# A change to a kernel

A Trainium2 kernel in raw Bass. Each change is traced through the code before it is run; then its result is given, and at the end why.

## The inputs

From the reference program:

~~~python
kernel_name = 'mk_perceiver_d4_seqx_r8_4cad73'
~~~

The reference program's inputs, by name, type and shape:

~~~text
x: float32 [4, 128, 128]
ctx_1024: float32 [4, 2048, 128]
mask_SxS2_bk1: bool [128, 2048]
L0_xattn_Wq: float32 [128, 128]
L0_xattn_bq: float32 [128]
L0_xattn_Wk: float32 [128, 128]
L0_xattn_bk: float32 [128]
L0_xattn_Wv: float32 [128, 128]
L0_xattn_bv: float32 [128]
L0_xattn_Wo: float32 [128, 128]
L0_xattn_bo: float32 [128]
L0_attn_ln_g: float32 [128]
L0_attn_ln_b: float32 [128]
L0_attn_w1_w: float32 [128, 128]
L0_attn_w1_b: float32 [128]
L0_attn_v1_w: float32 [128, 128]
L0_attn_v1_b: float32 [128]
L0_attn_w2_w: float32 [128, 128]
L0_attn_w2_b: float32 [128]
L0_attn_conv_w: float32 [128, 1, 3]
L0_attn_A_log: float32 [128, 16]
L0_attn_D_skip: float32 [128]
L0_attn_W_dt: float32 [128, 128]
L0_attn_b_dt: float32 [128]
L0_attn_W_B: float32 [128, 16]
L0_attn_W_C: float32 [128, 16]
L0_ffn_Wg: float32 [128, 8]
L0_ffn_W1: float32 [8, 128, 512]
L0_ffn_b1: float32 [8, 512]
L0_ffn_W2: float32 [8, 512, 128]
L0_ffn_b2: float32 [8, 128]
L1_xattn_Wq: float32 [128, 128]
L1_xattn_Wk: float32 [128, 128]
L1_xattn_Wv: float32 [128, 128]
L1_xattn_wq_h: float32 [128, 8]
L1_xattn_bq_h: float32 [8]
L1_xattn_wk_h: float32 [128, 8]
L1_xattn_bk_h: float32 [8]
L1_xattn_wv_h: float32 [128, 8]
L1_xattn_bv_h: float32 [8]
L1_xattn_Wo: float32 [128, 128]
L1_attn_Wqkv: float32 [128, 384]
L1_attn_bqkv: float32 [384]
L1_attn_Wproj: float32 [128, 128]
L1_attn_bproj: float32 [128]
L1_ffn_W_base: float32 [128, 128]
L1_ffn_b_base: float32 [128]
L1_ffn_W_enc: float32 [8, 128, 32]
L1_ffn_b_enc: float32 [8, 32]
L1_ffn_W_dec: float32 [8, 32, 128]
L1_ffn_b_dec: float32 [8, 128]
L1_ffn_W_down: float32 [8, 128, 64]
L1_ffn_b_down: float32 [8, 64]
L1_ffn_W_up: float32 [8, 64, 128]
L1_ffn_b_up: float32 [8, 128]
L1_ffn_connected_idx: int32 [8]
L2_xattn_Wq: float32 [128, 128]
L2_xattn_bq: float32 [128]
L2_xattn_Wk: float32 [128, 128]
L2_xattn_bk: float32 [128]
L2_xattn_Wv: float32 [128, 128]
L2_xattn_bv: float32 [128]
L2_attn_W_in: float32 [128, 128]
L2_attn_b_in: float32 [128]
L2_attn_B_mat: float32 [128, 16]
L2_attn_C_mat: float32 [16, 128]
L2_attn_W_B: float32 [128, 128]
L2_attn_b_B: float32 [128]
L2_attn_W_D: float32 [128, 128]
L2_attn_b_D: float32 [128]
L2_attn_W_out: float32 [128, 128]
L2_attn_b_out: float32 [128]
L2_attn_W_ig: float32 [128, 16]
L2_attn_b_ig: float32 [16]
L2_attn_W_fg: float32 [128, 16]
L2_attn_b_fg: float32 [16]
L2_attn_gamma: float32 [128]
L2_attn_beta: float32 [128]
L2_ffn_gate_w: float32 [16, 128]
L2_ffn_w1: float32 [16, 128, 512]
L2_ffn_w2: float32 [16, 512, 128]
L3_xattn_g_norm: float32 [128]
L3_xattn_null_kv: float32 [2, 64]
L3_xattn_Wq: float32 [128, 1024]
L3_xattn_Wkv: float32 [128, 2048]
L3_xattn_q_scale: float32 [64]
L3_xattn_k_scale: float32 [64]
L3_xattn_Wout: float32 [1024, 128]
L3_xattn_g_out: float32 [128]
L3_attn_Wq: float32 [128, 128]
L3_attn_Wk: float32 [128, 128]
L3_attn_Wv: float32 [128, 128]
L3_attn_Wfc: float32 [128, 128]
L3_attn_bfc: float32 [128]
L3_attn_gamma: float32 [128]
L3_attn_beta: float32 [128]
L3_ffn_input_ids: int32 [2, 64]
L3_ffn_gate_w: float32 [16, 128]
L3_ffn_gate_b: float32 [16]
L3_ffn_w13: float32 [16, 128, 128]
L3_ffn_w2: float32 [16, 128, 64]
L3_ffn_w13_s: float32 [128, 128]
L3_ffn_w2_s: float32 [128, 64]
~~~

## The kernel

This version passes the check below. Parts that the changes do not touch are left out, as marked.

~~~python
from contextlib import ExitStack
import concourse.bass as bass
import concourse.mybir as mybir
import numpy as np
F32 = mybir.dt.float32
I32 = mybir.dt.int32
U8 = mybir.dt.uint8
ALU = mybir.AluOpType
ACT = mybir.ActivationFunctionType
AX = mybir.AxisListType
P = 128
B = 4
T = B * P
S = 2048
# ... lines 15 to 17 left out
DH = 64
# ... lines 19 to 29 left out
    def sends(self, signal):
        self.made[signal] = self.made.get(signal, 0) + 1
        return 1
    def sent(self, signal):
        return self.made[signal]
    def due(self, signal, n=1, lag=0):
        self.seen[signal] = self.seen.get(signal, 0) + n
        value = self.seen[signal] - lag
        if isinstance(value, int) and value <= 0:
            return None
        return value * 16 if signal.startswith("dma_") else value
# ... lines 41 to 60 left out
def build(nc, d, cols, rows):
    with ExitStack() as ctx:
# ... lines 63 to 65 left out
        def sem(name):
            if name not in made:
                made[name] = ctx.enter_context(nc.semaphore(name))
            return made[name]
# ... lines 70 to 82 left out
        ACC = sb("ACC", [P, B, P])
# ... lines 84 to 90 left out
        WK = sb("WK", [P, H * DH])
# ... lines 92 to 96 left out
        PSUM = ctx.enter_context(nc.psum_tensor("PSUM", [P, 8, 512], F32))
        WC = CK[:, :, :].rearrange("p a b -> p (a b)")[:, 0:n_c]
        SPENT = WB[:, cols["l0a_w1"][1]:cols["l2f_WgT"][1]]
        SPARE = CK[:, :, :].rearrange("p a b -> p (a b)")[:, n_c:]
        def w(name, rows_=P):
            part, at, n = cols[name]
            return {"a": WA, "b": WB, "c": WC}[part][0:rows_, at:at + n]
# ... lines 104 to 106 left out
        def bank(k, rows_=P):
            return PSUM[0:rows_, k, :]
# ... lines 109 to 116 left out
        PE = Engine(nc.tensor)
        AC = Engine(nc.scalar)
        DV = Engine(nc.vector)
        PO = Engine(nc.gpsimd)
        mm, tp = nc.tensor.matmul, nc.tensor.transpose
        act, ve = nc.scalar.activation, nc.vector
# ... lines 123 to 194 left out
        LS = (SPARE[:, 0:2048], SPARE[:, 2048:4096])
        L9INV, OT8 = W8[:, 0:1024], W8[:, 1024:2048]
# ... lines 197 to 203 left out
        OAT = ACC
# ... lines 205 to 224 left out
        PICK2 = ARENA[0:16, 2048 + PAIRS * 3 * P:2048 + PAIRS * 3 * P + 16 * DH]
# ... lines 226 to 283 left out
        def _(gpsimd):
# ... lines 285 to 302 left out
            for half in range(2):
# ... lines 304 to 319 left out
            for t in range(TILES - 1):
# ... lines 321 to 324 left out
                nc.gpsimd.tensor_tensor(LS[b % 2], LS[b % 2], PR[:, t % 2, :], ALU.add)\
# ... lines 326 to 332 left out
        def _(scalar):
# ... lines 334 to 414 left out
            for half in range(2):
                if half:
                    nc.scalar.wait_ge(sem("l0a_scan"), AC.due("l0a_scan"))
                for n in range(8):
                    last = act(DA[:, n * 512:(n + 1) * 512], DT, ACT.Exp, scale=ANEG[:, half * 8 + n:half * 8 + n + 1])
# ... lines 420 to 524 left out
            def probs(t, half):
                nc.scalar.wait_ge(sem("l3x_scores_taken"), AC.due("l3x_scores_taken", n=2))
                p = PR[:, t % 2, half * 1024:(half + 1) * 1024]
                act(p, p, ACT.Exp, bias=SHIFT).then_inc(sem("l3x_probs"), AC.sends("l3x_probs"))
            def keep_contexts(b):
                nc.scalar.wait_ge(sem("l3x_values"), KEY_TILES * (b + 1))
                for half in range(2):
                    act(YT9[:, half * 1024:(half + 1) * 1024], PSUM[:, 4 + 2 * half:6 + 2 * half, :].rearrange("p c n -> p (c n)"),
                        ACT.Copy).then_inc(sem("l3x_contexts_kept"), AC.sends("l3x_contexts_kept"))
            def keep_values(b, first=0, last=2):
                if b:
                    nc.scalar.wait_ge(sem("l3x_out_kept"), b)
                for k in range(first, last):
                    nc.scalar.wait_ge(sem("l3x_o"), 2 * b + k + 1)
                    act(OT8[:, k * 512:(k + 1) * 512], bank(k if b < B - 1 else 2 + k), ACT.Copy)\
                        .then_inc(sem("l3x_o_kept"), AC.sends("l3x_o_kept"))
            probs(0, 0)
            probs(0, 1)
            for t in range(TILES):
# ... lines 544 to 548 left out
                if b >= 0 and k == SUMS_AT:
                    nc.scalar.wait_ge(sem("l3x_l"), b + 1)
                    act(L9INV, PSUM[:, 0:2, :].rearrange("p c n -> p (c n)"), ACT.Copy).then_inc(sem("l3x_l_kept"), AC.sends("l3x_l_kept"))
# ... lines 552 to 581 left out
        def _(vector):
# ... lines 583 to 585 left out
                last.then_inc(sem("dve_step"), DV.sends("dve_step"))
                nc.vector.wait_ge(sem("dve_step"), DV.sent("dve_step"))
                for b in range(B):
                    last = ve.bn_aggr(MV[:, b, :], ST[:, b, :])
                last.then_inc(sem("dve_step"), DV.sends("dve_step"))
                nc.vector.wait_ge(sem("dve_step"), DV.sent("dve_step"))
# ... lines 592 to 602 left out
                last.then_inc(sem("dve_step"), DV.sends("dve_step"))
                nc.vector.wait_ge(sem("dve_step"), DV.sent("dve_step"))
                for b in range(B):
                    last = ve.bn_aggr(MV[:, b, :], ST[:, b, :])
                last.then_inc(sem("dve_step"), DV.sends("dve_step"))
                nc.vector.wait_ge(sem("dve_step"), DV.sent("dve_step"))
                ve.tensor_scalar(VE[:, :], MV[:, :, 1], EPS, None, ALU.add).then_inc(sem("variance"), DV.sends("variance"))
                nc.vector.wait_ge(sem("rstd"), DV.due("rstd"))
                ve.tensor_copy(RFIRST[:, :], RSTD[:, :]).then_inc(sem("dve_step"), DV.sends("dve_step"))
                nc.vector.wait_ge(sem("dve_step"), DV.sent("dve_step"))
                ve.tensor_tensor(VE[:, :], MV[:, :, 1], RFIRST[:, :], ALU.mult).then_inc(sem("dve_step"), DV.sends("dve_step"))
                nc.vector.wait_ge(sem("dve_step"), DV.sent("dve_step"))
                ve.tensor_tensor(VE[:, :], VE[:, :], RFIRST[:, :], ALU.mult).then_inc(sem("dve_step"), DV.sends("dve_step"))
                nc.vector.wait_ge(sem("dve_step"), DV.sent("dve_step"))
                ve.tensor_scalar(VE[:, :], VE[:, :], EPS, None, ALU.add).then_inc(sem("variance"), DV.sends("variance"))
                nc.vector.wait_ge(sem("rstd"), DV.due("rstd"))
                ve.tensor_tensor(RFIRST[:, :], RFIRST[:, :], RSTD[:, :], ALU.mult).then_inc(sem("dve_step"), DV.sends("dve_step"))
                nc.vector.wait_ge(sem("dve_step"), DV.sent("dve_step"))
# ... lines 621 to 626 left out
                ve.tensor_tensor(X[:, :, :], X[:, :, :], over(bias_row, B), ALU.add).then_inc(sem("dve_step"), DV.sends("dve_step"))
                nc.vector.wait_ge(sem("dve_step"), DV.sent("dve_step"))
# ... lines 629 to 632 left out
            def core_dve(groups, causal=None):
# ... lines 634 to 643 left out
                        ve.tensor_tensor(sx, s, over(causal, 4), ALU.add).then_inc(sem("dve_step"), DV.sends("dve_step"))
                        nc.vector.wait_ge(sem("dve_step"), DV.sent("dve_step"))
                        ve.tensor_reduce(MX[:, g % 2, :], sx, AX.X, ALU.max).then_inc(sem("dve_step"), DV.sends("dve_step"))
                        nc.vector.wait_ge(sem("dve_step"), DV.sent("dve_step"))
# ... lines 648 to 650 left out
                        ve.tensor_reduce(MX[:, g % 2, :], s, AX.X, ALU.max).then_inc(sem("dve_step"), DV.sends("dve_step"))
                        nc.vector.wait_ge(sem("dve_step"), DV.sent("dve_step"))
# ... lines 653 to 665 left out
                ve.reciprocal(L_INV[:, 0:4 * groups], L_SUM[:, 0:4 * groups]).then_inc(sem("dve_step"), DV.sends("dve_step"))
                nc.vector.wait_ge(sem("dve_step"), DV.sent("dve_step"))
# ... lines 668 to 697 left out
                .then_inc(sem("dve_step"), DV.sends("dve_step"))
            nc.vector.wait_ge(sem("dve_step"), DV.sent("dve_step"))
            ve.scalar_tensor_tensor(out=conv, in0=CB[:, :, 1:P + 1], scalar=w("l0a_conv")[:, 1:2], in1=conv,
                                    op0=ALU.mult, op1=ALU.add).then_inc(sem("dve_step"), DV.sends("dve_step"))
            nc.vector.wait_ge(sem("dve_step"), DV.sent("dve_step"))
# ... lines 703 to 713 left out
                .then_inc(sem("dve_step"), DV.sends("dve_step"))
            nc.vector.wait_ge(sem("dve_step"), DV.sent("dve_step"))
# ... lines 716 to 719 left out
                .then_inc(sem("dve_step"), DV.sends("dve_step"))
            nc.vector.wait_ge(sem("dve_step"), DV.sent("dve_step"))
# ... lines 722 to 728 left out
            ve.tensor_tensor(DTU, DT, U, ALU.mult).then_inc(sem("dve_step"), DV.sends("dve_step"))
            nc.vector.wait_ge(sem("dve_step"), DV.sent("dve_step"))
            for half in range(2):
                for n in range(8):
                    nc.vector.wait_ge(sem("l0a_bc"), DV.due("l0a_bc"))
                    if half:
                        nc.vector.wait_ge(sem("l0a_added"), DV.due("l0a_added"))
                    ve.tensor_tensor(DBU[:, n * 512:(n + 1) * 512], bank(SPREAD_BANKS[(n + half * 16) % 6]), DTU, ALU.mult)\
# ... lines 737 to 741 left out
                for n in range(8):
                    nc.vector.wait_ge(sem("l0a_bc"), DV.due("l0a_bc"))
                    ve.tensor_tensor(DBU[:, n * 512:(n + 1) * 512], HS[:, n * 512:(n + 1) * 512],
                                     bank(SPREAD_BANKS[(n + 8 + half * 16) % 6]), ALU.mult)\
# ... lines 746 to 748 left out
                .then_inc(sem("dve_step"), DV.sends("dve_step"))
            nc.vector.wait_ge(sem("dve_step"), DV.sent("dve_step"))
# ... lines 751 to 756 left out
            ve.tensor_copy(LG[:, 0:32], PSUM[:, 5, 0:32]).then_inc(sem("dve_step"), DV.sends("dve_step"))
            nc.vector.wait_ge(sem("dve_step"), DV.sent("dve_step"))
# ... lines 759 to 762 left out
            last.then_inc(sem("dve_step"), DV.sends("dve_step"))
            nc.vector.wait_ge(sem("dve_step"), DV.sent("dve_step"))
# ... lines 765 to 768 left out
                .then_inc(sem("dve_step"), DV.sends("dve_step"))
            nc.vector.wait_ge(sem("dve_step"), DV.sent("dve_step"))
            nc.vector.wait_ge(sem("gate_exp"), DV.due("gate_exp"))
            ve.tensor_tensor(gx, gx, lg, ALU.mult).then_inc(sem("dve_step"), DV.sends("dve_step"))
            nc.vector.wait_ge(sem("dve_step"), DV.sent("dve_step"))
            ve.tensor_reduce(GS, gx, AX.X, ALU.add).then_inc(sem("dve_step"), DV.sends("dve_step"))
            nc.vector.wait_ge(sem("dve_step"), DV.sent("dve_step"))
            ve.reciprocal(GS, GS).then_inc(sem("dve_step"), DV.sends("dve_step"))
            nc.vector.wait_ge(sem("dve_step"), DV.sent("dve_step"))
# ... lines 778 to 780 left out
            ve.memset(EACC[:, :, :], 0.0).then_inc(sem("dve_step"), DV.sends("dve_step"))
            nc.vector.wait_ge(sem("dve_step"), DV.sent("dve_step"))
# ... lines 783 to 785 left out
                    ve.tensor_tensor(X[:, :, :], X[:, :, :], bank4(7), ALU.add).then_inc(sem("dve_step"), DV.sends("dve_step"))
                    nc.vector.wait_ge(sem("dve_step"), DV.sent("dve_step"))
# ... lines 788 to 797 left out
            ve.tensor_copy(NEG, MASK8[:, :]).then_inc(sem("dve_step"), DV.sends("dve_step"))
            nc.vector.wait_ge(sem("dve_step"), DV.sent("dve_step"))
            ve.tensor_scalar(KEEP, NEG, -1.0, 1.0, ALU.mult, ALU.add).then_inc(sem("dve_step"), DV.sends("dve_step"))
            nc.vector.wait_ge(sem("dve_step"), DV.sent("dve_step"))
            ve.tensor_scalar(NEG, NEG, MASKED, None, ALU.mult).then_inc(sem("dve_step"), DV.sends("dve_step"))
# ... lines 803 to 822 left out
            ve.reciprocal(LINV, LSUM).then_inc(sem("dve_step"), DV.sends("dve_step"))
# ... lines 824 to 926 left out
            ve.reciprocal(LINV, LSUM).then_inc(sem("dve_step"), DV.sends("dve_step"))
# ... lines 928 to 965 left out
            def block9_scales_dve():
# ... lines 967 to 972 left out
                ve.tensor_scalar(SCRC, SCRC, 8.0, None, ALU.mult).then_inc(sem("dve_step"), DV.sends("dve_step"))
                nc.vector.wait_ge(sem("dve_step"), DV.sent("dve_step"))
                ve.tensor_reduce(TOP, SCR, AX.X, ALU.max).then_inc(sem("dve_step"), DV.sends("dve_step"))
                nc.vector.wait_ge(sem("dve_step"), DV.sent("dve_step"))
                ve.tensor_reduce(LOW, SCR, AX.X, ALU.min).then_inc(sem("dve_step"), DV.sends("dve_step"))
                nc.vector.wait_ge(sem("dve_step"), DV.sent("dve_step"))
                ve.scalar_tensor_tensor(out=TOP, in0=LOW, scalar=-1.0, in1=TOP, op0=ALU.mult, op1=ALU.max)\
                    .then_inc(sem("dve_step"), DV.sends("dve_step"))
                nc.vector.wait_ge(sem("dve_step"), DV.sent("dve_step"))
                ve.tensor_scalar(SHIFT, TOP, -1.0, SAFE_EXPONENT, ALU.mult, ALU.add).then_inc(sem("dve_step"), DV.sends("dve_step"))
                nc.vector.wait_ge(sem("dve_step"), DV.sent("dve_step"))
                ve.tensor_scalar(SHIFT, SHIFT, 0.0, None, ALU.min).then_inc(sem("l3x_scales"), DV.sends("l3x_scales"))
                nc.vector.wait_ge(sem("l3x_scales"), DV.sent("l3x_scales"))
                ve.tensor_tensor(NKH, row("l3x_nk"), row("l3x_nk"), ALU.mult).then_inc(sem("dve_step"), DV.sends("dve_step"))
                nc.vector.wait_ge(sem("dve_step"), DV.sent("dve_step"))
                ve.tensor_reduce(NSS, NKH, AX.X, ALU.add).then_inc(sem("dve_step"), DV.sends("dve_step"))
                nc.vector.wait_ge(sem("dve_step"), DV.sent("dve_step"))
                ve.tensor_scalar(NSS, NSS, 1e-24, None, ALU.max).then_inc(sem("l3x_null_square"), DV.sends("l3x_null_square"))
                nc.vector.wait_ge(sem("l3x_null_square"), DV.sent("l3x_null_square"))
                nc.vector.wait_ge(sem("key_norms"), DV.due("key_norms"))
                ve.reciprocal(RK[:, :, :], RK[:, :, :]).then_inc(sem("dve_step"), DV.sends("dve_step"))
                nc.vector.wait_ge(sem("dve_step"), DV.sent("dve_step"))
                nc.vector.wait_ge(sem("l3x_null_rnorm"), DV.due("l3x_null_rnorm"))
                ve.tensor_scalar(NKC, w("l3x_nkc"), NSS, None, ALU.mult).then_inc(sem("dve_step"), DV.sends("dve_step"))
                nc.vector.wait_ge(sem("dve_step"), DV.sent("dve_step"))
                ve.tensor_copy(NKH[:, 0:32], NKC.broadcast_to([P, 32])).then_inc(sem("l3x_null_key"), DV.sends("l3x_null_key"))
                nc.vector.wait_ge(sem("l3x_null_key"), DV.sent("l3x_null_key"))
            norm_dve(X)
            nc.vector.wait_ge(sem("logits"), DV.due("logits"))
            lp = PSUM[:, 5, 0:B * 16].rearrange("p (b e) -> p b e", b=B)
            lg = LG.rearrange("p (b e) -> p b e", b=B)
            gx = GX.rearrange("p (b e) -> p b e", b=B)
            ve.tensor_reduce(GS, lp, AX.X, ALU.max).then_inc(sem("dve_step"), DV.sends("dve_step"))
            nc.vector.wait_ge(sem("dve_step"), DV.sent("dve_step"))
            ve.tensor_tensor(lg, lp, each(GS, 16), ALU.is_equal).then_inc(sem("l2f_onehot"), DV.sends("l2f_onehot"))
            nc.vector.wait_ge(sem("l2f_onehot"), DV.sent("l2f_onehot"))
            ve.tensor_tensor(gx, lp, each(GS, 16), ALU.subtract).then_inc(sem("gate_shifted"), DV.sends("gate_shifted"))
            nc.vector.wait_ge(sem("gate_shifted"), DV.sent("gate_shifted"))
            nc.vector.wait_ge(sem("l2f_places"), DV.due("l2f_places"))
            ve.tensor_tensor(GATE, PSUM[:, 6, 0:B * 16], LG, ALU.mult).then_inc(sem("dve_step"), DV.sends("dve_step"))
            nc.vector.wait_ge(sem("dve_step"), DV.sent("dve_step"))
            slots = row("iota")[:, 1:CAPACITY + 1]
            ve.tensor_tensor(PLACED.rearrange("p (a c) -> p a c", c=CAPACITY), each(GATE, CAPACITY),
                             over(slots, B * 16), ALU.is_equal)\
                .then_inc(sem("l2f_onehot"), DV.sends("l2f_onehot"))
            nc.vector.wait_ge(sem("l2f_onehot"), DV.sent("l2f_onehot"))
            nc.vector.wait_ge(sem("gate_exp"), DV.due("gate_exp"))
            ve.tensor_reduce(GS, gx, AX.X, ALU.add).then_inc(sem("dve_step"), DV.sends("dve_step"))
            nc.vector.wait_ge(sem("dve_step"), DV.sent("dve_step"))
            ve.reciprocal(GS, GS).then_inc(sem("dve_step"), DV.sends("dve_step"))
            nc.vector.wait_ge(sem("dve_step"), DV.sent("dve_step"))
            block9_scales_dve()
            nc.vector.wait_ge(sem("l2f_part_kept"), DV.due("l2f_part_kept", n=2))
            for g in range(PAIRS8):
                due = DV.due("l2f_combined", lag=2)
                if due is not None:
                    nc.vector.wait_ge(sem("l2f_combined"), due)
                for i in range(2):
                    nc.vector.wait_ge(sem("l2f_turned"), DV.due("l2f_turned"))
                    ve.tensor_copy(PLACED_T[:, 2 * (g % 2) + i, :], bank(1 + i, CAPACITY))\
                        .then_inc(sem("l2f_turned_kept"), DV.sends("l2f_turned_kept"))
            nc.vector.wait_ge(sem("l2f_combined"), DV.due("l2f_combined", n=0))
            for b in range(B):
                last = ve.scalar_tensor_tensor(out=X[:, b, :], in0=PSUM[:, 7, b * P:(b + 1) * P], scalar=GS[:, b:b + 1],
                                               in1=X[:, b, :], op0=ALU.mult, op1=ALU.add)
            last.then_inc(sem("x_ready"), DV.sends("x_ready"))
            nc.vector.wait_ge(sem("x_ready"), DV.sent("x_ready"))
            norm_twice_dve()
            q4 = QN.rearrange("p b (h e) -> p b h e", h=H)
            for b in range(B):
                nc.vector.wait_ge(sem("l3x_squares"), DV.due("l3x_squares"))
                ve.tensor_reduce(QSS[:, b * H:(b + 1) * H], Q2[:, b % 2, :].rearrange("p (h e) -> p h e", h=H),
                                 AX.X, ALU.add)\
                    .then_inc(sem("l3x_squares_summed"), DV.sends("l3x_squares_summed"))
            nc.vector.wait_ge(sem("l3x_squares_summed"), DV.sent("l3x_squares_summed"))
            ve.tensor_scalar(QSS, QSS, 1e-24, None, ALU.max).then_inc(sem("l3x_squares_ready"), DV.sends("l3x_squares_ready"))
            nc.vector.wait_ge(sem("l3x_squares_ready"), DV.sent("l3x_squares_ready"))
            nc.vector.wait_ge(sem("l3x_norms"), DV.due("l3x_norms"))
            ve.reciprocal(QSS, QSS).then_inc(sem("dve_step"), DV.sends("dve_step"))
            nc.vector.wait_ge(sem("dve_step"), DV.sent("dve_step"))
# ... lines 1053 to 1059 stand in the diff
                    nc.vector.wait_ge(sem("l3x_scores"), 2 * t + q // 2 + 1)
                if q == 0:
                    if t >= 2:
                        nc.vector.wait_ge(sem("l3x_values"), t - 1)
                        nc.vector.wait_ge(sem("l3x_summed"), t - 1)
                r, i = q // 2, q % 2
                rk = RK[:, t // 4, :].rearrange("p (t j x) -> p t j x", t=4, j=4)[:, t % 4, :, 2 * r + i]
                ve.tensor_tensor(PR[:, k, q * 512:(q + 1) * 512].rearrange("p (j n) -> p j n", j=4),
                                 bank(q).rearrange("p (j n) -> p j n", j=4), each(rk, P), ALU.mult)\
                    .then_inc(sem("l3x_scores_taken"), DV.sends("l3x_scores_taken"))
            def begin_sums(b):
                if b >= 2:
                    nc.vector.wait_ge(sem("l3x_l"), b - 1)
                ve.tensor_scalar(LS[b % 2], PN, w("l3x_first")[:, b:b + 1], None, ALU.mult)\
                    .then_inc(sem("l3x_l_begun"), DV.sends("l3x_l_begun"))
            def invert_sums(b, k):
                if k == 0:
                    nc.vector.wait_ge(sem("l3x_l_kept"), b + 1)
                ve.reciprocal(L9INV[:, k * 256:(k + 1) * 256], L9INV[:, k * 256:(k + 1) * 256])\
                    .then_inc(sem("dve_step"), DV.sends("dve_step"))
            def scale_out(b):
                nc.vector.wait_ge(sem("dve_step"), DV.sent("dve_step"))
                nc.vector.wait_ge(sem("l3x_o_kept"), 2 * b + 2)
                ve.tensor_tensor(OT8, OT8, L9INV, ALU.mult).then_inc(sem("l3x_o_ready"), DV.sends("l3x_o_ready"))
# ... lines 1084 to 1094 stand in the diff
                ve.tensor_copy(OAT[:, b, :], PSUM[:, 0 if b < B - 1 else 4, 0:P]).then_inc(sem("l3x_out_kept"), DV.sends("l3x_out_kept"))
            nc.vector.wait_ge(sem("l3x_null"), DV.due("l3x_null"))
            begin_sums(0)
            for q in range(4):
                scale(0, q)
            for t in range(TILES):
                more = t + 1 < TILES
                begins = more and (t + 1) % KEY_TILES == 0
                b, k = t // KEY_TILES - 1, t % KEY_TILES
                if more:
                    for q in range(4):
                        scale(t + 1, q)
                if begins:
                    begin_sums((t + 1) // KEY_TILES)
                if b >= 0 and 1 <= k <= 4:
                    invert_sums(b, k - 1)
                if b >= 0 and k == 5:
                    scale_out(b)
                if b >= 0 and k == OUT_AT:
                    finish_out(b)
            finish_last()
            finish_out(B - 1)
            nc.vector.wait_ge(sem("l3x_out_kept"), DV.sent("l3x_out_kept"))
            norm_dve(OAT, turned=False)
            ve.tensor_tensor(ACC[:, :, :], HN[:, :, :], over(row("l3x_go"), B), ALU.mult)\
                .then_inc(sem("dve_step"), DV.sends("dve_step"))
            nc.vector.wait_ge(sem("dve_step"), DV.sent("dve_step"))
            ve.tensor_tensor(X[:, :, :], X[:, :, :], ACC[:, :, :], ALU.add).then_inc(sem("x_ready"), DV.sends("x_ready"))
            nc.vector.wait_ge(sem("x_ready"), DV.sent("x_ready"))
            norm_dve(X)
            lift_dve(row("l3a_bfc"))
            nc.vector.wait_ge(sem("v_rows"), DV.due("v_rows"))
            ve.tensor_copy(V3, bank4(7)).then_inc(sem("v_kept"), DV.sends("v_kept"))
            nc.vector.wait_ge(sem("v_kept"), DV.sent("v_kept"))
            core_dve(1, w("causal"))
            nc.vector.wait_ge(sem("values_summed"), DV.due("values_summed"))
            ve.tensor_tensor(ACC[:, :, :], bank4(6), each(L_INV[:, 0:B], P), ALU.mult)\
                .then_inc(sem("dve_step"), DV.sends("dve_step"))
            nc.vector.wait_ge(sem("dve_step"), DV.sent("dve_step"))
            ve.tensor_tensor(ACC[:, :, :], ACC[:, :, :], V3, ALU.add).then_inc(sem("dve_step"), DV.sends("dve_step"))
            nc.vector.wait_ge(sem("dve_step"), DV.sent("dve_step"))
            norm_dve(ACC)
            tail_dve()
            norm_dve(X)
            nc.vector.wait_ge(sem("l3f_scores"), DV.due("l3f_scores"))
            lg = LG.rearrange("p (b e) -> p b e", b=B)
            gx = GX.rearrange("p (b e) -> p b e", b=B)
            ve.tensor_scalar(LG, LG, 0.5, 0.5, ALU.mult, ALU.add).then_inc(sem("dve_step"), DV.sends("dve_step"))
            nc.vector.wait_ge(sem("dve_step"), DV.sent("dve_step"))
            ve.tensor_tensor(gx, lg, over(row("l3f_gb"), B), ALU.add).then_inc(sem("dve_step"), DV.sends("dve_step"))
            nc.vector.wait_ge(sem("dve_step"), DV.sent("dve_step"))
            for b in range(B):
                last = ve.max(M8[:, b, :], gx[:, b, :])
            last.then_inc(sem("dve_step"), DV.sends("dve_step"))
            nc.vector.wait_ge(sem("dve_step"), DV.sent("dve_step"))
            ve.tensor_tensor(gx, gx, M8[:, :, 3:4].broadcast_to([P, B, 16]), ALU.is_ge)\
                .then_inc(sem("dve_step"), DV.sends("dve_step"))
            nc.vector.wait_ge(sem("dve_step"), DV.sent("dve_step"))
            ve.tensor_tensor(lg, lg, gx, ALU.mult).then_inc(sem("dve_step"), DV.sends("dve_step"))
            nc.vector.wait_ge(sem("dve_step"), DV.sent("dve_step"))
            ve.tensor_reduce(GS, lg, AX.X, ALU.add).then_inc(sem("dve_step"), DV.sends("dve_step"))
            nc.vector.wait_ge(sem("dve_step"), DV.sent("dve_step"))
            ve.reciprocal(GS, GS).then_inc(sem("dve_step"), DV.sends("dve_step"))
            nc.vector.wait_ge(sem("dve_step"), DV.sent("dve_step"))
            ve.tensor_scalar(GS, GS, 2.5 * 0.5, None, ALU.mult).then_inc(sem("dve_step"), DV.sends("dve_step"))
            nc.vector.wait_ge(sem("dve_step"), DV.sent("dve_step"))
            ve.tensor_tensor(GATE.rearrange("p (b e) -> p b e", b=B), lg, each(GS, 16), ALU.mult)\
                .then_inc(sem("gates_ready"), DV.sends("gates_ready"))
            nc.vector.wait_ge(sem("gates_ready"), DV.sent("gates_ready"))
            for p in range(PAIRS):
                k = p % 2
                nc.vector.wait_ge(sem("l3f_tanh"), DV.due("l3f_tanh"))
                due = DV.due("l3f_down", lag=2)
                if due is not None:
                    nc.vector.wait_ge(sem("l3f_down"), due)
                ve.scalar_tensor_tensor(out=HP[:, k, :], in0=TG[:, k, :], scalar=1.0, in1=bank(1 + 2 * k),
                                        op0=ALU.add, op1=ALU.mult)\
                    .then_inc(sem("dve_step"), DV.sends("dve_step"))
                nc.vector.wait_ge(sem("dve_step"), DV.sent("dve_step"))
                if p < PAIRS - 1:
                    ve.tensor_tensor(HP[:, k, :], HP[:, k, :], bank(2 + 2 * k), ALU.mult).then_inc(sem("dve_step"), DV.sends("dve_step"))
                    nc.vector.wait_ge(sem("dve_step"), DV.sent("dve_step"))
                    nc.vector.wait_ge(sem("l3f_gate"), DV.due("l3f_gate"))
                    ve.tensor_tensor(HP[:, k, :], HP[:, k, :], bank(5 + k), ALU.mult).then_inc(sem("l3f_h"), DV.sends("l3f_h"))
# ... lines 1179 to 1188 left out
        def _(tensor):
# ... lines 1190 to 1204 left out
            def add_squares(halves):
                for h in halves:
# ... lines 1207 to 1209 left out
                    for j in range(4):
                        last = mm(PSUM[32 * j:32 * j + 32, 0, :], w("l3x_pick")[:, 32 * (h % 2):32 * (h % 2) + 32],
                                  KSQ[(4 * h + j) % 6], start=h % 2 == 0, stop=h % 2 == 1, skip_group_check=True)
# ... lines 1213 to 1328 left out
            def add_state(half, n):
                nc.tensor.wait_ge(sem("l0a_bc_taken"), 16 * half + 8 + n + 1)
                mm(bank(1), ident, DBU[:, n * 512:(n + 1) * 512], start=half == 0 and n == 0,
                    stop=half == 1 and n == 7, skip_group_check=True)\
                    .then_inc(sem("l0a_added"), PE.sends("l0a_added"))
            for half in range(2):
                for k in range(22 * half, 16 * half + 14):
                    spread(k)
                for n in range(8):
                    add_state(half, n)
                    if 16 * half + 14 + n < 32:
                        spread(16 * half + 14 + n)
# ... lines 1341 to 1401 left out
            def pieces_pe(part):
                for j in range(H):
                    at = part * P + j * HD
# ... lines 1405 to 1456 left out
            mm(PSUM[:, 5, 0:32], w("ones"), SM[:, 0:32], start=True, stop=True).then_inc(sem("l1f_loss"), PE.sends("l1f_loss"))
            nc.tensor.wait_ge(sem("l1f_losses"), PE.due("l1f_losses"))
            for b in range(B):
                sl = slice(b * P, (b + 1) * P)
# ... lines 1461 to 1486 left out
            mm(bank(6), w("l2a_Cmat", 16), HR[0:16, :], start=False, stop=True).then_inc(sem("l2a_mm"), PE.sends("l2a_mm"))
            nc.tensor.wait_ge(sem("l2a_kept"), PE.due("l2a_kept"))
            for b in range(B):
                sl = slice(b * P, (b + 1) * P)
                mm(PSUM[:, 7, sl], YT[:, sl], w("l2a_Wout"), start=True, stop=False)
                last = mm(PSUM[:, 7, sl], XP[:, sl], ident, start=False, stop=True)
            last.then_inc(sem("l2a_out"), PE.sends("l2a_out"))
            turn_pe()
            nc.tensor.wait_ge(sem("turned_kept"), PE.due("turned_kept"))
            logits_pe(w("l2f_WgT"), 16)
            nc.tensor.wait_ge(sem("l2f_onehot"), PE.due("l2f_onehot"))
            for b in range(B):
                for c in range(b + 1):
                    last = mm(PSUM[:, 6, b * 16:(b + 1) * 16], w("upto") if c == b else w("ones"),
                              LG[:, c * 16:(c + 1) * 16], start=c == 0, stop=c == b)
            last.then_inc(sem("l2f_places"), PE.sends("l2f_places"))
            nc.tensor.wait_ge(sem("l2f_onehot"), PE.due("l2f_onehot"))
            for s in range(2):
                for b in range(B):
                    at = b * SLOTS + s * HALF
                    last = mm(PSUM[:, 1 + s, 0:HALF], HN[:, b, :], PLACED[:, at:at + HALF], start=b == 0, stop=b == B - 1)
                last.then_inc(sem("l2f_part"), PE.sends("l2f_part"))
            def first(g):
                due = PE.due("hidden_kept", lag=2)
                if due is not None:
                    nc.tensor.wait_ge(sem("hidden_kept"), due)
                for i in range(2):
                    e = 2 * g + i
                    for c in range(FC):
                        at = (i * FC + c) * CAPACITY
                        last = mm(PSUM[:, 3 + g % 2, at:at + CAPACITY], E8[e][:, c * P:(c + 1) * P],
                                  XD[:, e * CAPACITY:(e + 1) * CAPACITY], start=True, stop=True)
                last.then_inc(sem("hidden"), PE.sends("hidden"))
            def turn_placed(g):
                if g:
                    nc.tensor.wait_ge(sem("l2f_turned_kept"), 2 * g)
                for i in range(2):
                    for b in range(B):
                        at = b * SLOTS + (2 * g + i) * CAPACITY
                        last = tp(PSUM[0:CAPACITY, 1 + i, b * P:(b + 1) * P], PLACED[:, at:at + CAPACITY], ident)
                    last.then_inc(sem("l2f_turned"), PE.sends("l2f_turned"))
            def second(g):
                nc.tensor.wait_ge(sem("hidden_kept"), N2 * FC + g + 1)
                for i in range(2):
                    for c in range(FC):
                        h = g * PW + (i * FC + c) * CAPACITY
                        last = mm(PSUM[0:CAPACITY, 5 + g % 2, i * P:(i + 1) * P], HID8[:, h:h + CAPACITY],
                                  E8[2 * g + i][:, FF + c * P:FF + (c + 1) * P], start=c == 0, stop=c == FC - 1)
                last.then_inc(sem("l2f_part"), PE.sends("l2f_part"))
            def combine(g):
                nc.tensor.wait_ge(sem("l2f_turned_kept"), 2 * g + 2)
                nc.tensor.wait_ge(sem("l2f_part_kept"), 2 + g + 1)
                for i in range(2):
                    for b in range(B):
                        last = mm(PSUM[:, 7, b * P:(b + 1) * P], PLACED_T[:, 2 * (g % 2) + i, b * P:(b + 1) * P],
                                  OS[:, g % 2, i * P:(i + 1) * P], start=g == 0 and i == 0 and b == 0,
                                  stop=g == PAIRS8 - 1 and i == 1, skip_group_check=True)
                last.then_inc(sem("l2f_combined"), PE.sends("l2f_combined"))
            nc.tensor.wait_ge(sem("dma_moe8_early"), PE.due("dma_moe8_early", n=2))
            nc.tensor.wait_ge(sem("l2f_part_kept"), PE.due("l2f_part_kept"))
            first(0)
            nc.tensor.wait_ge(sem("l2f_part_kept"), PE.due("l2f_part_kept"))
            first(1)
            for g in range(PAIRS8):
                turn_placed(g)
                if g == 0:
                    nc.tensor.wait_ge(sem("dma_moe8"), PE.due("dma_moe8"))
                if g == 2:
                    nc.tensor.wait_ge(sem("dma_moe8_late"), PE.due("dma_moe8_late"))
                second(g)
                if g + 2 < PAIRS8:
                    first(g + 2)
                if g:
                    combine(g - 1)
            combine(PAIRS8 - 1)
            nc.tensor.wait_ge(sem("dma_wc"), PE.due("dma_wc"))
            turn_pe()
            nc.tensor.wait_ge(sem("turned_kept"), PE.due("turned_kept"))
            for b in range(B):
                for c in range(2):
# ... lines 1567 to 1573 stand in the diff
            nc.tensor.wait_ge(sem("l3x_q_scaled"), B)
            nc.tensor.wait_ge(sem("l3x_null_key"), PE.due("l3x_null_key"))
            for b in range(B):
                for q in range(4):
                    r = DH * (q % 2)
                    c0 = 4 * (q // 2)
                    last = mm(PSUM[32 * b:32 * b + 32, 2 + q, :], NKH[r:r + DH, 0:32], QSC[r:r + DH, c0:c0 + 4, b * P:(b + 1) * P],
                              start=True, stop=True)
            last.then_inc(sem("l3x_null_scores"), PE.sends("l3x_null_scores"))
            nc.tensor.wait_ge(sem("l3x_null"), PE.due("l3x_null"))
            def scores(t):
                b, g = t // KEY_TILES, t // 4
                if t % 4 == 0:
                    nc.tensor.wait_ge(sem("dma_keys_back%d" % (g % 2)), 16 * (g // 2 + 1))
                for half in range(2):
                    if t:
                        nc.tensor.wait_ge(sem("l3x_scores_taken"), 4 * (t - 1) + 2 * half + 2)
                    b0, k = (t - 2) // KEY_TILES - 1, (t - 2) % KEY_TILES
                    if half == 0 and b0 >= 0:
                        if k == SUMS_AT:
                            nc.tensor.wait_ge(sem("l3x_l_kept"), b0 + 1)
                        if k == VALUES_AT:
                            nc.tensor.wait_ge(sem("l3x_o_kept"), 2 * b0 + 2)
                        if k == OUT_AT:
                            nc.tensor.wait_ge(sem("l3x_out_kept"), b0 + 1)
                    for j in range(4):
                        c = 4 * half + j
                        for i in range(2):
                            last = mm(PSUM[:, 2 * half + i, j * P:(j + 1) * P],
                                      KG[DH * i:DH * (i + 1), g % 2, c, (t % 4) * P:(t % 4 + 1) * P],
                                      QSC[DH * i:DH * (i + 1), c, b * P:(b + 1) * P], start=True, stop=True)
                    last.then_inc(sem("l3x_scores"), PE.sends("l3x_scores"))
            def finish_sums(b):
                end = b == B - 1
                nc.tensor.wait_ge(sem("l3x_summed"), KEY_TILES * (b + 1) - end)
# ... lines 1609 to 1620 stand in the diff
                end = b == B - 1
                if not end:
                    nc.tensor.wait_ge(sem("l3x_scores_taken"), 4 * (KEY_TILES * (b + 1) + VALUES_AT + 1) + 2)
                for k in range(2):
                    nc.tensor.wait_ge(sem("l3x_contexts_kept"), 2 * b + k + 1)
                    out = 2 + k if end else k
                    for i in range(2):
                        mm(PSUM[DH * i:DH * (i + 1), out, :], w("l3x_nvr")[32 * b:32 * b + 1, :],
                           PN[32 * b:32 * b + 1, (2 * k + i) * 512:(2 * k + i + 1) * 512], start=True, stop=False, skip_group_check=True)
                    for c in range(4 * k, 4 * k + 4):
                        for i in range(2):
                            h, at = 2 * c + i, (2 * k + i) * 512 + (c % 4) * P
                            last = mm(PSUM[DH * i:DH * (i + 1), out, (c % 4) * P:(c % 4 + 1) * P],
# ... lines 1634 to 1648 stand in the diff
            for t in range(TILES):
                b, k = t // KEY_TILES - 1, t % KEY_TILES
                if t + 1 < TILES:
                    scores(t + 1)
                for q in range(4):
                    if q % 2 == 0:
                        nc.tensor.wait_ge(sem("l3x_probs"), 2 * t + q // 2 + 1)
                        if b >= 0 and k == 0:
                            nc.tensor.wait_ge(sem("l3x_contexts_kept"), 2 * b + q // 2 + 1)
                    last = mm(bank(4 + q), CTK[:, t, :], PR[:, t % 2, q * 512:(q + 1) * 512], start=k == 0,
                              stop=k == KEY_TILES - 1)
                    if q == 1 and b >= 0:
                        if k == SUMS_AT:
                            finish_sums(b)
                        if k == VALUES_AT:
                            finish_values(b)
                        if k == OUT_AT:
                            finish_out(b)
# ... lines 1667 to 1672 stand in the diff
            mm(bank(5), w("l3a_Wq"), HT[:, :], start=True, stop=True).then_inc(sem("l3a_qk"), PE.sends("l3a_qk"))
            mm(bank(6), w("l3a_Wk"), HT[:, :], start=True, stop=True).then_inc(sem("l3a_qk"), PE.sends("l3a_qk"))
            for b in range(B):
                last = mm(PSUM[:, 7, b * P:(b + 1) * P], hT(b), w("l3a_Wv"), start=True, stop=True)
            last.then_inc(sem("v_rows"), PE.sends("v_rows"))
            nc.tensor.wait_ge(sem("l3a_qk_kept"), PE.due("l3a_qk_kept", n=2))
            nc.tensor.wait_ge(sem("v_kept"), PE.due("v_kept"))
            core_pe(1, lambda g, j: QT[:, j * P:(j + 1) * P], lambda g, j: KT3[:, j * P:(j + 1) * P],
                    lambda g, j: V3[:, j, :], lambda g, j: PSUM[:, 6, j * P:(j + 1) * P])
            turn_pe()
            nc.tensor.wait_ge(sem("turned_kept"), PE.due("turned_kept"))
            tail_pe(w("l3a_Wfc"))
            turn_pe()
            nc.tensor.wait_ge(sem("turned_kept"), PE.due("turned_kept"))
            logits_pe(w("l3f_WgT"), 16)
            nc.tensor.wait_ge(sem("dma_experts"), PE.due("dma_experts"))
            def up(p):
                k = p % 2
                due = PE.due("l3f_h", lag=2)
                if due is not None:
                    nc.tensor.wait_ge(sem("l3f_h"), due)
                for c in range(2):
                    last = mm(bank(1 + 2 * k + c), E11[:, p, c * P:(c + 1) * P], HT[:, :], start=True, stop=True)
                last.then_inc(sem("l3f_up"), PE.sends("l3f_up"))
            def gate(p):
                if p < PAIRS - 1:
                    mm(bank(5 + p % 2), PICK2[:, p * P:(p + 1) * P], GT[0:16, :], start=True, stop=True)\
                        .then_inc(sem("l3f_gate"), PE.sends("l3f_gate"))
            def down(p):
                nc.tensor.wait_ge(sem("l3f_h"), p + 1)
                rows_ = P if p < PAIRS - 1 else DH
                for b in range(B):
                    last = mm(PSUM[:, 7, b * P:(b + 1) * P], HP[0:rows_, p % 2, b * P:(b + 1) * P],
                              E11[0:rows_, p, 2 * P:3 * P], start=p == 0 and b == 0, stop=p == PAIRS - 1, skip_group_check=True)
                last.then_inc(sem("l3f_down"), PE.sends("l3f_down"))
            up(0)
            up(1)
            nc.tensor.wait_ge(sem("gates_ready"), PE.due("gates_ready"))
            for b in range(B):
                last = tp(PSUM[0:16, 6, b * P:(b + 1) * P], GATE[:, b * 16:(b + 1) * 16], ident)
            last.then_inc(sem("gates_turned"), PE.sends("gates_turned"))
            nc.tensor.wait_ge(sem("gates_kept"), PE.due("gates_kept"))
            gate(0)
            gate(1)
            for p in range(PAIRS):
                down(p)
                if p + 2 < PAIRS:
                    up(p + 2)
                    gate(p + 2)
def pack(parts):
    where, out, at = {}, [], 0
    for name, a in parts:
        full = np.zeros((P, a.shape[1]), a.dtype)
        full[:a.shape[0]] = a
        where[name] = (at, a.shape[1])
        out.append(full)
        at += a.shape[1]
    return where, np.concatenate(out, axis=1)
def lay_out(i):
    c = lambda v: np.ascontiguousarray(v)
    col = lambda v: v.reshape(-1, 1)
    eye = np.eye(P, dtype=np.float32)
    k = np.arange(P)
    a = [("ident", eye), ("ones", np.ones((P, P), np.float32)),
         ("headmask", (k[:, None] // HD == np.arange(H)[None]).astype(np.float32)),
         ("l0x_WqT", i["L0_xattn_Wq"].T), ("l0x_WkT", i["L0_xattn_Wk"].T), ("l0x_WvT", i["L0_xattn_Wv"].T),
         ("l0x_WoT", i["L0_xattn_Wo"].T), ("l0x_bq", col(i["L0_xattn_bq"])), ("l0x_bk", col(i["L0_xattn_bk"])),
         ("l0x_bv", col(i["L0_xattn_bv"]))]
    enc, dec = i["L1_ffn_W_enc"], i["L1_ffn_W_dec"]
    down, up = i["L1_ffn_W_down"], i["L1_ffn_W_up"]
    b = [("causal", np.where(k[:, None] >= k[None], 0.0, FAR).astype(np.float32)),
         ("upto", (k[:, None] <= k[None]).astype(np.float32)),
         ("l0a_w1", i["L0_attn_w1_w"]), ("l0a_v1", i["L0_attn_v1_w"]), ("l0a_w2", i["L0_attn_w2_w"]),
         ("l0a_Wdt", i["L0_attn_W_dt"]), ("l0a_WB", i["L0_attn_W_B"]), ("l0a_WC", i["L0_attn_W_C"]),
         ("l0a_Alog", i["L0_attn_A_log"]), ("l0a_conv", i["L0_attn_conv_w"].reshape(P, 3)),
         ("l0a_g", col(i["L0_attn_ln_g"])), ("l0a_b", col(i["L0_attn_ln_b"])), ("l0a_w1b", col(i["L0_attn_w1_b"])),
         ("l0a_v1b", col(i["L0_attn_v1_b"])), ("l0a_bdt", col(i["L0_attn_b_dt"])), ("l0a_D", col(i["L0_attn_D_skip"])),
         ("l0f_Wg", i["L0_ffn_Wg"]), ("l0f_b2", i["L0_ffn_b2"]),
         ("l0f_b1", i["L0_ffn_b1"].reshape(-1, P).T),
         ("l1x_WkT", i["L1_xattn_Wk"].T), ("l1x_WvT", i["L1_xattn_Wv"].T), ("l1x_wkh", i["L1_xattn_wk_h"]),
# ... lines 1753 to 1774 left out
         ("l3x_pick", np.stack([(k[:, None] // DH + 2 * r == np.arange(32)[None]) for r in range(2)], 1).reshape(P, 64).astype(np.float32)),
# ... lines 1776 to 1778 left out
    cc = [("l3x_Wq", i["L3_xattn_Wq"]),
          ("l3x_Wv", wkv[:, H * DH:]),
# ... lines 1781 to 1789 left out
    for part, parts in (("a", a), ("b", b), ("c", cc)):
        where, arrays["w" + part] = pack(parts)
        cols.update({n: (part, *v) for n, v in where.items()})
# ... lines 1793 to 1798 left out
    arrays["wk"] = c(wkv[:, :H * DH])
# ... lines 1800 to 1812 left out
    for p in range(9):
        for q in range(2):
# ... lines 1815 to 1817 left out
            pairs[p, :, q * DH:(q + 1) * DH] = w13e[:DH].T
            pairs[p, :, P + q * DH:P + (q + 1) * DH] = w13e[DH:].T
            pairs[p, q * DH:(q + 1) * DH, 2 * P:] = w2e.T
    pick = np.repeat(np.eye(P, 16, dtype=np.float32), DH, axis=1)
# ... lines 1822 to 1835 left out
~~~

## The check

Each version is built for the chip and then run in the instruction-level simulator with its race detector on. The run must end, and the outputs must be finite and agree with the reference within bounds. A version can fail by a data race, a semaphore race, a deadlock, NaN or inf, wrong values, a read of memory that it has not written, or a refusal by the build. The simulator fills memory that was never written with NaN and refuses most reads of bytes that still belong to an earlier tile.

## Change 1, to the kernel above

~~~diff
--- before.py
+++ after.py
@@ -1053,7 +1053,7 @@
             for b in range(B):
                 q = PSUM[:, 2 * b:2 * b + 2, :].rearrange("p c (h e) -> p (c h) e", e=DH)
                 ve.tensor_tensor(q4[:, b, :, :], q, each(QSS[:, b * H:(b + 1) * H], DH), ALU.mult)\
-                    .then_inc(sem("l3x_q_rows"), DV.sends("l3x_q_rows"))
+                    .then_inc(sem("l3x_inverted"), DV.sends("l3x_inverted"))
             def scale(t, q):
                 k = t % 2
                 if q % 2 == 0:
@@ -1084,11 +1084,13 @@
             def finish_last():
                 nc.vector.wait_ge(sem("l3x_l"), B)
                 for k in range(2):
-                    half = slice(k * 512, (k + 1) * 512)
-                    ve.reciprocal(L9INV[:, half], bank(k)).then_inc(sem("dve_step"), DV.sends("dve_step"))
-                    nc.vector.wait_ge(sem("dve_step"), DV.sent("dve_step"))
-                    nc.vector.wait_ge(sem("l3x_o_kept"), 2 * B - 1 + k)
-                    ve.tensor_tensor(OT8[:, half], OT8[:, half], L9INV[:, half], ALU.mult)\
+                    half = slice(k * 256, (k + 1) * 256)
+                    ve.reciprocal(L9INV[:, half], PSUM[:, 0, half]).then_inc(sem("l3x_inverted"), DV.sends("l3x_inverted"))
+                nc.vector.wait_ge(sem("l3x_o_kept"), 2 * B)
+                for k in range(2):
+                    nc.vector.wait_ge(sem("l3x_l"), B + k + 1)
+                    part = OT8.rearrange("p (c n) -> p c n", c=2)[:, :, k * 256:(k + 1) * 256]
+                    ve.tensor_tensor(part, part, PSUM[:, 0:2, k * 256:(k + 1) * 256], ALU.mult)\
                         .then_inc(sem("l3x_o_ready"), DV.sends("l3x_o_ready"))
             def finish_out(b):
                 nc.vector.wait_ge(sem("l3x_out"), b + 1)
@@ -1567,7 +1569,7 @@
                     last = mm(bank(2 * b + c), hT(b), w("l3x_Wq")[:, c * 512:(c + 1) * 512], start=True, stop=True)
                 last.then_inc(sem("l3x_q"), PE.sends("l3x_q"))
             for b in range(B):
-                nc.tensor.wait_ge(sem("l3x_q_rows"), PE.due("l3x_q_rows"))
+                nc.tensor.wait_ge(sem("l3x_inverted"), PE.due("l3x_inverted"))
                 for c in range(8):
                     last = tp(PSUM[:, 2 * b + c // 4, (c % 4) * P:(c % 4 + 1) * P], QN[:, b, c * P:(c + 1) * P], ident)
                 last.then_inc(sem("l3x_q_turned"), PE.sends("l3x_q_turned"))
@@ -1609,12 +1611,15 @@
                 nc.tensor.wait_ge(sem("l3x_scores_taken"), 4 * TILES if end else 4 * (KEY_TILES * (b + 1) + SUMS_AT + 1) + 2)
                 for q in range(4):
                     i = q % 2
-                    last = mm(PSUM[DH * i:DH * (i + 1), q // 2, :], w("ones")[:, 0:DH], LS[b % 2][:, q * 512:(q + 1) * 512],
-                              start=True, stop=not end, skip_group_check=True)
+                    if end:
+                        mm(PSUM[32 * q:32 * q + 32, 0, :], w("ones")[:, 0:32], LS[b % 2][:, q * 512:(q + 1) * 512],
+                           start=True, stop=False, skip_group_check=True)
+                    else:
+                        last = mm(PSUM[DH * i:DH * (i + 1), q // 2, :], w("ones")[:, 0:DH], LS[b % 2][:, q * 512:(q + 1) * 512],
+                                  start=True, stop=True, skip_group_check=True)
                 if end:
                     for q in range(4):
-                        i = q % 2
-                        last = mm(PSUM[DH * i:DH * (i + 1), q // 2, :], w("ones")[:, 0:DH],
+                        last = mm(PSUM[32 * q:32 * q + 32, 0, :], w("ones")[:, 0:32],
                                   PR[:, (TILES - 1) % 2, q * 512:(q + 1) * 512], start=False, stop=True, skip_group_check=True)
                 last.then_inc(sem("l3x_l"), PE.sends("l3x_l"))
             def finish_values(b):
@@ -1634,15 +1639,24 @@
                                       w("l3x_Wv")[:, h * DH:(h + 1) * DH], YT9[:, at:at + P],
                                       start=False, stop=True, skip_group_check=True)
                     last.then_inc(sem("l3x_o"), PE.sends("l3x_o"))
+            def spread_last():
+                for k in range(2):
+                    nc.tensor.wait_ge(sem("l3x_inverted"), B + 2)
+                    for q in range(4):
+                        i = q % 2
+                        last = mm(PSUM[DH * i:DH * (i + 1), q // 2, k * 256:(k + 1) * 256], w("ones")[32 * q:32 * q + 1, 0:DH],
+                                  L9INV[32 * q:32 * q + 1, k * 256:(k + 1) * 256], start=True, stop=True, skip_group_check=True)
+                    last.then_inc(sem("l3x_l"), PE.sends("l3x_l"))
             def finish_out(b):
                 k = 0 if b < B - 1 else 4
                 if b < B - 1:
                     nc.tensor.wait_ge(sem("l3x_scores_taken"), 4 * (KEY_TILES * (b + 1) + OUT_AT + 1) + 2)
-                for c in range(8):
-                    if c % 4 == 0:
-                        nc.tensor.wait_ge(sem("l3x_o_ready"), b + 1 + (b == B - 1 and c == 4))
+                for n in range(8):
+                    c = (0, 1, 4, 5, 2, 3, 6, 7)[n] if b == B - 1 else n
+                    if n % 4 == 0:
+                        nc.tensor.wait_ge(sem("l3x_o_ready"), b + 1 + (b == B - 1 and n == 4))
                     last = mm(PSUM[:, k, 0:P], OT8[:, c * P:(c + 1) * P], w("l3x_Wout")[:, c * P:(c + 1) * P],
-                              start=c == 0, stop=c == 7)
+                              start=n == 0, stop=n == 7)
                 last.then_inc(sem("l3x_out"), PE.sends("l3x_out"))
             nc.tensor.wait_ge(sem("dma_contexts"), PE.due("dma_contexts"))
             scores(0)
@@ -1667,6 +1681,7 @@
                 last.then_inc(sem("l3x_values"), PE.sends("l3x_values"))
             finish_sums(B - 1)
             finish_values(B - 1)
+            spread_last()
             finish_out(B - 1)
             turn_pe()
             nc.tensor.wait_ge(sem("turned_kept"), PE.due("turned_kept"))
~~~

### Trace

1. The hunks, in order.
- H1: the DVE scaling of `q4` now increments `l3x_inverted` instead of `l3x_q_rows`, B = 4 times.
- H2: `finish_last` on DVE. Two reciprocals read `PSUM[:, 0, half]` (256 columns each) into `L9INV[:, 0:512]` and increment `l3x_inverted`. One wait on `l3x_o_kept` >= 8. Two multiplies of `OT8` viewed as [P, 2, 256] with `PSUM[:, 0:2, k*256:(k+1)*256]`, after `l3x_l` >= B + k + 1, incrementing `l3x_o_ready`.
- H3: the PE wait before the query transposes moves to `l3x_inverted`.
- H4: `finish_sums` for the last batch writes bank 0 only, quadrant q for chunk q, with `ones[:, 0:32]`.
- H5: new `spread_last` on PE: K = 1 matmuls from partition 32q of `ones` and `L9INV` into banks 0 and 1, incrementing `l3x_l` twice. `finish_out` reorders c for the last batch.
- H6: `spread_last()` is called between `finish_values(B - 1)` and `finish_out(B - 1)`.

2. Semaphore rename (H1, H3). DVE raises `l3x_inverted` to 1..4, and `PE.due` returns 1..4 for b = 0..3. The reciprocals raise it to 5 and 6, and `spread_last` waits for B + 2 = 6. Can 5 or 6 meet an early wait? The reciprocals follow `l3x_l` >= 4, which PE sends long after those four waits. All increments come from DVE, whose queue is strict FIFO. Whether lines left out use `l3x_q_rows` is not visible.

3. Counts on `l3x_l`. `finish_sums` sends 1, 2, 3 in the loop and 4 at the end; `spread_last` sends 5 and 6. DVE waits for 4, then 5 (k = 0) and 6 (k = 1). The ScalarE waits `b + 1` and the `begin_sums` waits `b - 1` stay at or below 3. Each wait has a matching send.

4. `finish_sums(3)` (H4). Four `start=True` matmuls write partitions 0-31, 32-63, 64-95, 96-127 of bank 0, all 512 columns. The Trainium skill, "PSUM — Partial Sum Buffer", says a first matmul clears the written-bits only on the quadrants it writes, so the four groups are independent, and the `start=False` pass adds the last `PR` chunk. Operands start at partition 0 with K = 128, one row tile. Is bank 0 free? The wait `l3x_scores_taken` >= `4 * TILES` covers the last DVE score reads. Quadrant q then holds the sums of chunk q.

5. Reciprocals (H2). They read bank 0 after `l3x_l` >= 4, while PE runs `finish_values(3)` with `out = 2 + k`, banks 2 and 3. ScalarE `keep_values` reads `bank(2 + k)`. No bank is shared. `L9INV` was last read by `scale_out(2)` on the same engine, a write after a read, and DVE's wait for `l3x_out` >= 3 in `finish_out(2)` covers it, since PE sends that after its wait for `l3x_o_ready` >= 3. The old `dve_step` wait is removed; the reader of `L9INV` is now PE, guarded by `l3x_inverted` >= 6.

6. Values in `spread_last`. For chunk q the output goes to partitions 64·(q % 2).., bank q // 2, column n taking `L9INV[32q, n]`, the inverse sum of chunk q at column n. That is the layout the old code built in banks 0 and 1. All matmuls have `start=True, stop=True`, so cleared bits do no harm, and the data of the k = 0 columns stays. `OT8` column c·512 + k·256 + n pairs with bank c, column k·256 + n, as before. Bank 0 is overwritten only after both reciprocals, by the wait for 6.

7. Operand legality. The stationary operand is `ones[32q:32q+1, 0:64]` and the moving one `L9INV[32q:32q+1, 256 columns]`, both starting at 0, 32, 64, 96. Outputs start at partition 0 or 64 with 64 rows. The multiply has one PSUM input. These forms are legal starts for tile positions.

8. Row tiles within one bank. q = 0 writes bank 0, partitions 0-63, from row tile 0; q = 1 writes bank 0, partitions 64-127, from row tile 32, with no wait between. The same skill page quotes the vendor that different row tiles may not access one bank at the same time, while the measured error is for one bank and quadrant. Here the quadrants differ. The k = 1, q = 0 matmul uses the same row tile and quadrants as k = 0, q = 0. This is a possible conflict under a by-bank rule, not an established one.

9. PE writes against DVE reads after `spread_last` starts. PE trip k = 0: four matmuls into banks 0 and 1, columns 0:256, and `l3x_l` becomes 5. PE trip k = 1: the wait `l3x_inverted` >= 6 is already met, so four matmuls into banks 0 and 1, columns 256:512, all four quadrants, follow at once. DVE trip k = 0 waits only for `l3x_o_kept` >= 8 and `l3x_l` >= 5, then reads `PSUM[:, 0:2, 0:256]` on all 128 partitions. Does anything order that read against the k = 1 matmuls?
- The read after the matmuls would need `l3x_l` >= 6; the wait is `B + k + 1` = 5.
- The matmuls after the read would need a wait on `l3x_o_ready` >= 4; the first such wait stands in `finish_out`, after `spread_last`.
- `l3x_o_kept` = 8 comes from ScalarE, which waits for `l3x_o` = 8, sent in `finish_values(3)`, before `spread_last`. It carries no order over the k = 1 matmuls.

The columns are disjoint, but the Trainium skill, "PSUM — Partial Sum Buffer", states that two engines on one bank and quadrant collide even at different addresses, and that PSUM is to be guarded by bank, not by address. PE writes and DVE reads of banks 0 and 1 are unordered in both directions: a PSUM bank conflict, absent from the semaphore graph on every schedule.

10. `finish_out(3)` (H5). `l3x_o_ready` is 3 after `scale_out(0..2)`, then 4 and 5. n = 0 waits for 4, n = 4 for 5. The k = 0 multiply covers `OT8` columns 0:256 and 512:768, that is c = 0, 1, 4, 5; k = 1 covers c = 2, 3, 6, 7. The tuple matches. The accumulation goes to bank 4, away from the DVE read of banks 0 and 1, with `start` at n = 0.

11. Deadlock. The chain is `l3x_l` 4, reciprocals, `l3x_inverted` 6, `l3x_l` 5 and 6, `l3x_o_ready` 4 and 5, `l3x_out` 4. `l3x_o_kept` 8 depends on earlier PE and DVE work. No cycle forms.

12. Weighing. Counts, layout and values close in steps 2 to 7, 10 and 11. Step 8 is a possible bank conflict between row tiles, met first if it counts. Step 9 is an unordered PE write and DVE read of the same banks and quadrants, with no line closing it. Both are the same kind of failure. The forecast is a data race in the form of a PSUM bank conflict on banks 0 and 1.

Verdict before the run: it fails with a data race (chance of passing: 10 in 100).

### Result

The version failed with a data race.

~~~text
PsumBankConflict: PSUM bank conflict (core 0): DVE READ(PSUM) and the earlier PE WRITE(PSUM) both use PSUM bank 0, partitions 0-31, and nothing orders them: the earlier instruction is PE instruction #3466 and engine DVE is only synchronized with PE instructions through #3465.
Prior Instruction I-8834 :  PE Matmult wait:S[l3x_inverted]>=6 out=[dt.float32@PSUM_set+256:[[4096, 64], [1, 256]]] in=[dt.float32@W8_set+256:[[2048, 1], [1, 256]], dt.float32@WA_set+128:[[787, 1], [1, 64]]] start_tensor_calc=True stop_tensor_calc=True tile_size=(32, 64) tile_position=(0, 0) 
Current Instruction I-4201 : DVE TensorTensor wait:S[l3x_l]>=5 out=[dt.float32@W8_set+1024:[[2048, 128], [512, 2], [1, 256]]] in=[dt.float32@W8_set+1024:[[2048, 128], [512, 2], [1, 256]], dt.float32@PSUM_set:[[4096, 128], [512, 2], [1, 256]]] op=AluOpType.mult  update:S[l3x_o_ready]++1
~~~

## Trying a fix

Step 9 found it: PE #3466, the k = 1, q = 0 matmul at PSUM offset 256 (bank 0), waits only for `l3x_inverted` >= 6; DVE I-4201 waits for `l3x_l` >= 5. Separate banks keep the overlap, which waiting for 6 would lose; 6 and 7 are free after `l3x_contexts_kept` >= 8.

~~~diff
--- before.py
+++ after.py
@@ -1091,5 +1091,5 @@
                     nc.vector.wait_ge(sem("l3x_l"), B + k + 1)
                     part = OT8.rearrange("p (c n) -> p c n", c=2)[:, :, k * 256:(k + 1) * 256]
-                    ve.tensor_tensor(part, part, PSUM[:, 0:2, k * 256:(k + 1) * 256], ALU.mult)\
+                    ve.tensor_tensor(part, part, PSUM[:, 6 * k:6 * k + 2, k * 256:(k + 1) * 256], ALU.mult)\
                         .then_inc(sem("l3x_o_ready"), DV.sends("l3x_o_ready"))
             def finish_out(b):
@@ -1645,5 +1645,5 @@
                     for q in range(4):
                         i = q % 2
-                        last = mm(PSUM[DH * i:DH * (i + 1), q // 2, k * 256:(k + 1) * 256], w("ones")[32 * q:32 * q + 1, 0:DH],
+                        last = mm(PSUM[DH * i:DH * (i + 1), 6 * k + q // 2, k * 256:(k + 1) * 256], w("ones")[32 * q:32 * q + 1, 0:DH],
                                   L9INV[32 * q:32 * q + 1, k * 256:(k + 1) * 256], start=True, stop=True, skip_group_check=True)
                     last.then_inc(sem("l3x_l"), PE.sends("l3x_l"))
~~~

The k = 1 matmuls now write banks 6 and 7 while the k = 0 multiply reads banks 0 and 1; the k = 1 multiply waits for `l3x_l` >= 6. PE passed `l3x_contexts_kept` >= 8 in `finish_values(3)`, so ScalarE has left banks 6 and 7, and `finish_out(3)` uses bank 4. No count moves. The remaining risk is the row tiles of step 8 or a left-out use of those banks, both judged small. Chance of passing: 88 in 100.

The patched version passed the check.

The run confirms that separate banks close the unordered pair and, not having been run on a chip, leaves the row tiles of step 8 open there. The patch cures the fault without new order and gives up no part of the change; it takes banks 6 and 7 in addition. A wait for `l3x_l` >= B + 2 before both multiplies would also order them, but without the overlap. Both lines were tested together.

## Why change 1 failed

The rule comes from the Trainium skill, "PSUM — Partial Sum Buffer": two engines on one bank and quadrant collide even at disjoint columns. A run on a chip could go wrong too, since that page reports error status 1004 and wrong read data when such accesses overlap. Before the change, `finish_last` read banks 0 and 1 only after `l3x_l` >= 4, and PE wrote only banks 2 to 4 from there through `finish_out(B - 1)`.

The trace in hindsight. Step 9 decided it, with the unordered pair and the wait value. The doubt of step 8 is settled for the checker: the patched version still has q = 0 and q = 1 writing one bank from row tiles 0 and 32 with no wait, and it passes. On a chip that form is not run, and the vendor's warning on row tiles stays open. Step 2 left other uses of `l3x_q_rows` to left-out lines; the patched version keeps the rename. Step 9 rested in part on where `keep_values(B - 1)` is called, which is left out.

To carry over. When two of TensorE, ScalarE and VectorE access PSUM, as when PE writes one column half of a result while VectorE reads the other, list bank and quadrant for each access. Two such accesses to the same bank and quadrant need an order through semaphores, whatever their columns; otherwise they must be moved to separate banks or quadrants.
